# A change to a kernel

A Trainium2 kernel in raw Bass. Each change is traced through the code before it is run; then its result is given, and at the end why.

## The inputs

From the reference program:

~~~python
kernel_name = 'mk_flamingo_gated_d1_seqx_r8_5c1ed3'
~~~

The reference program's inputs, by name, type and shape:

~~~text
x: float32 [32, 128, 128]
ctx_1024: float32 [32, 128, 128]
mask_BxSxS2_bk1: bool [32, 128, 128]
g_xattn: float32 [1]
g_ffn: float32 [1]
L0_xattn_Wq: float32 [128, 128]
L0_xattn_bq: float32 [128]
L0_xattn_Wk: float32 [128, 128]
L0_xattn_bk: float32 [128]
L0_xattn_Wv: float32 [128, 128]
L0_xattn_bv: float32 [128]
L0_xattn_Wo: float32 [128, 128]
L0_xattn_bo: float32 [128]
L0_ffn_Wg: float32 [128, 8]
L0_ffn_bg: float32 [8]
L0_ffn_Wt: float32 [128, 1]
L0_ffn_bt: float32 [1]
L0_ffn_W1: float32 [8, 128, 512]
L0_ffn_b1: float32 [8, 512]
L0_ffn_W2: float32 [8, 512, 128]
L0_ffn_b2: float32 [8, 128]
~~~

## The kernel

This version passes the check below. Parts that the changes do not touch are left out, as marked.

~~~python
from contextlib import ExitStack
import concourse.bass as bass
from concourse import mybir
F32 = mybir.dt.float32
F32R = mybir.dt.float32r
BF16 = mybir.dt.bfloat16
U8 = mybir.dt.uint8
I32 = mybir.dt.int32
ALU = mybir.AluOpType
ACT = mybir.ActivationFunctionType
AX = mybir.AxisListType
P = 128
B, S, D = 32, 128, 128
H, HD = 16, 8
E, FF = 8, 512
TOK = B * S
GB = 2
GT = GB * S
NG = B // GB
SLABS, ROWS = 4, 4
COMBOS = 4
FC = FF // P
CH = E * FC
BT = 512
NB = TOK // BT
TPB = BT // P
LAG = 4
HBUF = 8
NGATE = E + 1
EPS = 1e-5
SCALE = float(HD) ** -0.5
MASKED = -(2.0 ** 126)
MAX_THRESHOLD = 0.125
NW = 2 * E
BANKS = [["merged", "p23", "x2T", "gate"],
         ["p01", "p67", "heads"],
         ["inputs", "wo", "p45", "v"]]
OF_CUR = {"heads"}
OF_PRV = {"merged", "wo", "x2T", "gate"}
def bank_of(what):
    return [what in order for order in BANKS].index(True)
# ... lines 42 to 58 left out
def gated_block(nc, a):
# ... lines 60 to 62 left out
    with ctx:
        def sb(name, shape, dt, stack=ctx):
            return stack.enter_context(nc.sbuf_tensor(name, shape, dt))
        def sem(name):
            return ctx.enter_context(nc.semaphore(name))
        x_all = sb("x_all", [P, B, D], F32)
# ... lines 69 to 72 left out
        b1_sb = sb("b1_sb", [P, CH], F32)
        b2_sb = sb("b2_sb", [P, E], F32)
        ident = sb("ident_sb", [P, P], F32)
        ident_b = sb("ident_b", [P, P], BF16)
        gates = sb("gates", [P, 2], F32)
        tanh_g = sb("tanh_g", [P, 2], F32)
        def sa(name, shape, dt):
            return sb(name, shape, dt, phase_a)
# ... lines 81 to 125 left out
        rstd2 = sa("rstd2", [P, GB], F32)
        x2n = sa("x2n", [P, GB, D], F32)
        x2T = sa("x2T_sb", [P, GT], F32)
        w_raw = sa("w_raw", [P, 512], F32)
        logits = sa("logits", [P, B, NGATE], F32)
        g_max = sa("g_max", [P, B], F32)
        g_exp = sa("g_exp", [P, B, E], F32)
        g_sum = sa("g_sum", [P, B], F32)
        g_thr = sa("g_thr", [P, B], F32)
        w_parts = sa("w_parts", [P, B, 3 * E], BF16)
        phase_a.close()
        def sbb(name, shape, dt):
            return sb(name, shape, dt, phase_b)
        expert_wT = sbb("expert_wT", [P, TOK], BF16)
        sel_words = sbb("sel_words", [P, E * P // 4], I32)
        sel = sbb("sel_b", [P, E, P], BF16)
        h_sb = sbb("h_sb", [P, HBUF, BT], F32)
        h_high = sbb("h_high", [P, HBUF, BT], F32R)
        h_low = sbb("h_low", [P, HBUF, BT], F32R)
        w_row = sbb("w_row", [P, 2, BT], F32)
        weighted = sbb("weighted", [P, 2, BT], F32)
        yT = sbb("yT", [P, BT], F32)
        y_out = sbb("y_out", [P, TPB, D], F32)
        phase_b.close()
        psum_a = ExitStack()
        scores = psum_a.enter_context(nc.psum_tensor("scores", [P, 4, 512], F32))
        misc = psum_a.enter_context(nc.psum_tensor("misc", [P, 3, 512], F32))
        heads = psum_a.enter_context(nc.psum_tensor("heads", [P, GB, GT], F32))
        psum_a.close()
        psum_b = ExitStack()
        ps_h = psum_b.enter_context(nc.psum_tensor("ps_h", [P, 4, BT], F32))
        ps_w = psum_b.enter_context(nc.psum_tensor("ps_w", [P, BT], F32))
        ps_t = psum_b.enter_context(nc.psum_tensor("ps_t", [P, TPB, D], F32))
        ps_y = psum_b.enter_context(nc.psum_tensor("ps_y", [P, 2, BT], F32))
        psum_b.close()
        psum_g = ExitStack()
        ps_wT = psum_g.enter_context(nc.psum_tensor("ps_wT", [P, 4, 1024], BF16))
        psum_g.close()
        x_in = sem("x_in")
        x_rest_in = sem("x_rest_in")
        waited = sem("waited")
        wts_early_in = sem("wts_early_in")
        wts_in = sem("wts_in")
        ctx_in = sem("ctx_in")
        mask_in = sem("mask_in")
        w_in = sem("w_in")
        sel_in = sem("sel_in")
        const_pool = sem("const_pool")
        const_act = sem("const_act")
        bias_low_done = sem("bias_low_done")
        qk_w_done = sem("qk_w_done")
        ln1_stats = sem("ln1_stats")
        ln1_aggr = sem("ln1_aggr")
        ln1_pool = sem("ln1_pool")
        ln1_done = sem("ln1_done")
        pad_done = sem("pad_done")
# ... lines 182 to 211 left out
        x2high_done = sem("x2high_done")
        x2low_done = sem("x2low_done")
        masknxt_done = sem("masknxt_done")
        maskcur_done = sem("maskcur_done")
        wsplit_high = sem("wsplit_high")
        wsplit_done = sem("wsplit_done")
        g_dve = sem("g_dve")
        g_act = sem("g_act")
        g_full = sem("g_full")
        wT_zeroed = sem("wT_zeroed")
        g_copied = sem("g_copied")
        sel_done = sem("sel_done")
        h_full = sem("h_full")
        h_done = sem("h_done")
        high2_done = sem("high2_done")
        low2_done = sem("low2_done")
        w2_done = sem("w2_done")
        wrow_full = sem("wrow_full")
        wrow_done = sem("wrow_done")
        weighted_done = sem("weighted_done")
        added = sem("added")
        t_full = sem("t_full")
        t_read = sem("t_read")
        y_stored = sem("y_stored")
        block = ctx.enter_context(nc.Block())
        N_WTS_EARLY = 7 * 16
        N_WTS = 7 * 16
        def settle(eng):
            eng.sem_inc(waited, 1)
        def misc_wait_full(eng, what, it):
            k = bank_of(what)
            eng.wait_ge(misc_full[k], fills(what, it))
        def misc_wait_read(eng, what, it):
            k = bank_of(what)
            eng.wait_ge(misc_read[k], fills(what, it))
        def misc_wait_free(eng, what, it):
            k = bank_of(what)
            n = fills(what, it)
            if not (isinstance(n, int) and n == 1):
                eng.wait_ge(misc_read[k], n - 1)
        def last_heads(it):
            prv, cur, nxt = it
            if nxt is None and cur is None:
                return fills("heads", (NG - 2, NG - 1, None))
            return fills("p01" if nxt is not None else "heads", it) - 1
        def wait_count(eng, s, n):
            if not (isinstance(n, int) and n <= 0):
                eng.wait_ge(s, n)
        def fill_of(group, b, s):
            return group * (GB * SLABS // 2) + (b * (SLABS // 2) + s // 2 + 1)
        def loop(eng, body):
            body(None, None, 0)
            body(None, 0, 1)
            body(0, 1, 2)
            with eng.Fori(2, NG - 1) as cur:
                body(cur - 1, cur, cur + 1)
            body(NG - 2, NG - 1, None)
            body(NG - 1, None, None)
        def wait_spare_loads(eng):
            eng.wait_ge(ctx_in, 16 * (NG + 1))
            eng.wait_ge(mask_in, 16 * (NG + 1))
            eng.wait_ge(w_in, 16 * (NG + 1))
        def loop_b(eng, body):
            body(0)
            body(1)
            with eng.Fori(2, NB) as g:
                body(g)
        @block.sync
        def _(sp):
# ... lines 281 to 338 left out
                    sp.dma_start(k_cur[:].bitcast(F32), k_stack[:].bitcast(F32)).then_inc(kcur_in, 16)
                    for r in range(ROWS):
                        rows = slice(32 * r, 32 * r + 24)
                        sp.dma_start(q_masked[rows, :, r, :].bitcast(F32), q_stack[rows, :, :].bitcast(F32)).then_inc(qm_in, 16)
                    sp.wait_ge(maskcur_done, nxt + 1)
                    settle(sp)
                    sp.dma_start(mask_words[:], mask_v[at]).then_inc(mask_in, 16)
            loop(sp, body)
            out_v = a["out"].rearrange("(g t p) d -> g p t d", p=P, t=TPB)
            with sp.Fori(0, NB) as g:
                sp.wait_ge(t_read, g + 1)
                settle(sp)
                sp.dma_start(out_v[g], y_out[:]).then_inc(y_stored, 16)
            sp.wait_ge(y_stored, 16 * NB)
        @block.gpsimd
        def _(pool):
            nc.gpsimd.memset(power[:], -0.5).then_inc(const_pool, 1)
            nc.gpsimd.memset(v_pad[:], 0.0).then_inc(const_pool, 1)
            pool.wait_ge(const_pool, 2)
            vv = v_pad[:].rearrange("p b (hh o) c -> p (b hh) o c", o=2)
            nc.gpsimd.memset(vv[:, :, 0, 8:16], 1.0).then_inc(const_pool, 1)
            nc.gpsimd.memset(vv[:, :, 1, 24:32], 1.0).then_inc(const_pool, 1)
            nc.gpsimd.memset(k_masked[:].bitcast(F32), 0.0).then_inc(pad_done, 1)
            def first_norm(n, lo, hi):
                pool.wait_ge(ln1_aggr, hi)
                nc.gpsimd.tensor_scalar(rstd[:, lo:hi], mean_var[:, lo:hi, 1], EPS, 1.0, ALU.add, ALU.mult).then_inc(ln1_pool, 1)
                pool.wait_ge(ln1_pool, 4 * n + 1)
                nc.gpsimd.tensor_tensor(rstd[:, lo:hi], rstd[:, lo:hi], power[:, lo:hi], ALU.pow).then_inc(ln1_pool, 1)
                pool.wait_ge(ln1_pool, 4 * n + 2)
                nc.gpsimd.tensor_tensor(shift[:, lo:hi], mean_var[:, lo:hi, 0], rstd[:, lo:hi], ALU.mult).then_inc(ln1_pool, 1)
                pool.wait_ge(ln1_pool, 4 * n + 3)
                nc.gpsimd.tensor_scalar(shift[:, lo:hi], shift[:, lo:hi], -1.0, 0.0, ALU.mult, ALU.add).then_inc(ln1_pool, 1)
                pool.wait_ge(ln1_pool, 4 * n + 4)
            first_norm(0, 0, 2 * GB)
            for b in range(GB):
                nc.gpsimd.tensor_scalar(xn[:, b, :], x_all[:, b, :], rstd[:, b:b + 1], shift[:, b:b + 1],
                                        ALU.mult, ALU.add).then_inc(xn_done, 1)
            pool.wait_ge(wts_in, N_WTS)
            pool.wait_ge(qk_w_done, 1)
            nc.gpsimd.tensor_scalar(bo_row[:], bo_row[:], tanh_g[:, 0:1], 0.0, ALU.mult, ALU.add).then_inc(const_pool, 1)
            def body(prv, cur, nxt):
                if nxt is not None:
                    if cur is not None:
                        last = {None: (None, None, 0), 0: (None, 0, 1)}.get(prv if prv is None or isinstance(prv, int) else "x")
                        k = bank_of("inputs")
                        pool.wait_ge(misc_full[k], fills("inputs", last) if last else (cur - 1) * len(BANKS[k]) + fills("inputs", (0, 0, 0)))
                        settle(pool)
                        ts = bass.ds(cur * GB + GB, GB)
# ... lines 387 to 390 left out
                        nc.gpsimd.tensor_tensor(xn[:], xn[:], shift[:, ts].unsqueeze(2).to_broadcast([P, GB, D]),
                                                ALU.add).then_inc(xn_done, GB)
                if cur is not None:
                    if prv is not None:
                        misc_wait_read(pool, "wo", (prv, cur, nxt))
                        settle(pool)
                    nc.gpsimd.tensor_tensor(x_biased[:], x_all[:, bass.ds(cur * GB, GB), :],
                                            bo_row[:].unsqueeze(1).to_broadcast([P, GB, D]), ALU.add).then_inc(biased_done, 1)
                if prv is not None:
                    pool.wait_ge(var2_done, prv + 1)
                    settle(pool)
                    nc.gpsimd.tensor_tensor(rstd2[:], rstd2[:], power[:, 0:GB], ALU.pow).then_inc(rstd2_done, 1)
                if nxt is not None:
                    if cur is not None:
# ... lines 405 to 407 left out
                    settle(pool)
                    nc.gpsimd.tensor_copy(mask_nxt[:], mask_words[:].bitcast(U8)).then_inc(masknxt_done, 1)
                    pool.wait_ge(w_in, 16 * nxt + 16)
                    settle(pool)
                    nc.gpsimd.tensor_copy(w_high[:, bass.ds(nxt, 1), :], w_raw[:]).then_inc(wsplit_high, 1)
                    pool.wait_ge(wsplit_high, nxt + 1)
                    settle(pool)
                    nc.gpsimd.tensor_tensor(w_low[:, bass.ds(nxt, 1), :], w_raw[:],
                                            w_high[:, bass.ds(nxt, 1), :].bitcast(F32), ALU.subtract).then_inc(wsplit_done, 1)
                    if cur is not None:
                        pool.wait_ge(scoresT_full[1], fill_of(cur, GB - 1, SLABS - 1))
                        settle(pool)
                    nc.gpsimd.tensor_copy(mask_cur[:], mask_words[:].bitcast(U8)).then_inc(maskcur_done, 1)
                if cur is not None and prv is None:
                    first_norm(1, 2 * GB, B)
                if prv is not None:
                    pool.wait_ge(x2high_done, prv + 1)
                    settle(pool)
                    nc.gpsimd.tensor_tensor(x2_low[:, bass.ds(prv * GT, GT)], x2T[:],
                                            x2_high[:, bass.ds(prv * GT, GT)].bitcast(F32), ALU.subtract).then_inc(x2low_done, 1)
            pool.wait_ge(const_pool, 5)
            loop(pool, body)
            wait_spare_loads(pool)
            pool.wait_ge(x2high_done, NG)
            nc.gpsimd.memset(expert_wT[:], 0.0).then_inc(wT_zeroed, 1)
            nc.gpsimd.dma_start(sel_words[:], a["sel"]).then_inc(sel_in, 16)
            pool.wait_ge(sel_in, 16)
            nc.gpsimd.tensor_copy(sel[:].rearrange("p e m -> p (e m)"), sel_words[:].bitcast(U8)).then_inc(sel_done, 1)
            def body_b(g):
                for e in range(1, E):
                    pool.wait_ge(weighted_done, g * E + (e + 1))
                    if e > 1:
                        pool.wait_ge(added, g * (E - 1) + (e - 1))
                    nc.gpsimd.tensor_tensor(yT[:], yT[:], weighted[:, e % 2, :], ALU.add).then_inc(added, 1)
            loop_b(pool, body_b)
        @block.scalar
        def _(act):
            act.wait_ge(wts_early_in, N_WTS_EARLY)
            nc.scalar.activation(tanh_g[:], gates[:], ACT.Tanh).then_inc(qk_w_done, 1)
            nc.scalar.activation(wqk_high[:, SLABS * P:], wqk_raw[:, SLABS * P:], ACT.Copy).then_inc(qk_w_done, 1)
            nc.scalar.activation(wqk_high[:, 0:SLABS * P], wqk_raw[:, 0:SLABS * P], ACT.Copy).then_inc(qk_w_done, 1)
            nc.scalar.activation(wv_high[:], wv_raw, ACT.Copy).then_inc(qk_w_done, 1)
            nc.scalar.activation(ident_b[:], ident[:], ACT.Copy).then_inc(const_act, 1)
            nc.scalar.activation(masked_ident[:], ident[:], ACT.Copy, scale=MASKED).then_inc(const_act, 1)
            def exp_slab(cur, b, s):
                act.wait_ge(scoresT_full[s % 2], fill_of(cur, b, s))
                wait_count(act, pv_done[s // 2], cur * GB + b)
                nc.scalar.activation(probs[:, s // 2, (s % 2) * 4 * S:(s % 2 + 1) * 4 * S], scores[:, s % 2, :],
                                     ACT.Exp, scale=SCALE).then_inc(scoresT_read[s % 2], 1)
            def body(prv, cur, nxt):
                it = (prv, cur, nxt)
                def parts(i):
                    what = f"p{i}{i + 1}"
                    misc_wait_full(act, what, it)
                    if i >= SLABS:
                        misc_wait_read(act, f"p{i - 4}{i - 3}", it)
                    for k in range(2):
                        nc.scalar.activation(part[:, (i + k) % 4, :], misc[:, bank_of(what), k * GT:(k + 1) * GT], ACT.Identity,
                                             scale=low_rows[:, i + k:i + k + 1],
                                             bias=bqk_low[:, i + k:i + k + 1]).then_inc(part_done, 1)
                if nxt is not None:
                    misc_wait_full(act, "inputs", it)
                    nc.scalar.activation(inT_high[:], misc[:, bank_of("inputs"), :], ACT.Copy).then_inc(high_done, 1)
                if prv is not None:
                    misc_wait_full(act, "merged", it)
                    nc.scalar.activation(mergedT[:], misc[:, bank_of("merged"), 0:GT], ACT.Copy).then_inc(misc_read[0], 1)
                if nxt is not None:
                    if cur is None:
                        act.wait_ge(bias_low_done, 1)
                    parts(0)
                if cur is not None:
                    act.wait_ge(max_full, cur + 1)
                    wait_count(act, max_in, cur * 16)
                    nc.scalar.activation(maxT[:], heads[0:2 * H, 0, :], ACT.Copy).then_inc(maxT_done, 1)
                if nxt is not None:
                    parts(2)
# ... lines 484 to 490 left out
                if prv is not None:
                    misc_wait_full(act, "x2T", it)
                    wait_count(act, x2low_done, prv)
                    nc.scalar.activation(x2T[:], misc[:, bank_of("x2T"), 0:GT], ACT.Copy).then_inc(misc_read[0], 1)
                if prv is not None:
                    misc_wait_read(act, "x2T", it)
                    nc.scalar.activation(x2_high[:, bass.ds(prv * GT, GT)], x2T[:], ACT.Copy).then_inc(x2high_done, 1)
                if cur is not None:
                    act.wait_ge(pv_done[1], cur * GB + GB)
                    nc.scalar.activation(headsT[:], heads[:], ACT.Copy).then_inc(headsT_done, 1)
            loop(act, body)
            act.wait_ge(g_dve, 2)
            nc.scalar.activation(g_exp[:], g_exp[:], ACT.Exp).then_inc(g_act, 1)
            nc.scalar.activation(g_thr[:], logits[:, :, E], ACT.Exp, scale=-1.0).then_inc(g_act, 1)
            act.wait_ge(wT_zeroed, 1)
            for q in range(4):
                act.wait_ge(g_full, q + 1)
                nc.scalar.activation(expert_wT[0:3 * E, 1024 * q:1024 * (q + 1)], ps_wT[0:3 * E, q, :], ACT.Copy).then_inc(g_copied, 1)
            wait_spare_loads(act)
            act.wait_ge(wts_in, N_WTS)
            def body_b(g):
                for j in range(CH):
                    e = j // FC
                    act.wait_ge(h_full, g * CH + (j + 1))
                    wait_count(act, low2_done, g * CH + (j - HBUF + 1))
                    nc.scalar.activation(h_sb[:, j % HBUF, :], ps_h[:, j % 4, :], ACT.Gelu_apprx_tanh,
                                         bias=b1_sb[:, j:j + 1]).then_inc(h_done, 1)
                    if j % FC == 2:
                        act.wait_ge(wrow_full, g * E + (e + 1))
                        wait_count(act, weighted_done, g * E + (e - 1))
                        nc.scalar.activation(w_row[:, e % 2, :], ps_w[:], ACT.Copy).then_inc(wrow_done, 1)
            loop_b(act, body_b)
        @block.vector
        def _(dve):
            def ln1(lo, hi):
                for t in range(lo, hi):
                    nc.vector.bn_stats(stats[:, t, :], x_all[:, t, :]).then_inc(ln1_stats, 1)
                for t in range(lo, hi):
                    dve.wait_ge(ln1_stats, t + 1)
                    nc.vector.bn_aggr(mean_var[:, t, :], stats[:, t, :]).then_inc(ln1_aggr, 1)
# ... lines 531 to 535 left out
            dve.wait_ge(qk_w_done, 4)
            nc.vector.tensor_tensor(wqk_low[:], wqk_raw, wqk_high[:].bitcast(F32), ALU.subtract).then_inc(qk_w_done, 1)
            nc.vector.tensor_tensor(wv_low[:], wv_raw, wv_high[:].bitcast(F32), ALU.subtract).then_inc(qk_w_done, 1)
            def max_slab(group, b, s):
                dve.wait_ge(scoresN_full[s % 2], fill_of(group, b, s))
                nc.vector.tensor_reduce(neg_max[:, b, ROWS * s:ROWS * s + ROWS],
                                        scores[:, 2 + s % 2, :].rearrange("p (r k) -> p r k", k=S),
                                        AX.X, ALU.max, negate=True).then_inc(scoresN_read[s % 2], 1)
            def body(prv, cur, nxt):
                it = (prv, cur, nxt)
                def stacks(i):
                    k = bank_of(f"p{i}{i + 1}")
                    dve.wait_ge(part_done, nxt * (2 * SLABS) + (i + 2))
                    for j in (i, i + 1):
                        dst = (k_stack if j < SLABS else q_stack)[:, j % SLABS, :]
                        ins = nc.vector.scalar_tensor_tensor(dst, misc[:, k, (j - i) * GT:(j - i + 1) * GT], bqk[:, j:j + 1],
                                                             part[:, j % 4, :].bitcast(F32), ALU.add, ALU.subtract)
                    ins.then_inc(misc_read[k], 1)
                if nxt is not None:
                    dve.wait_ge(high_done, nxt + 1)
                    nc.vector.tensor_tensor(inT_low[:], misc[:, bank_of("inputs"), :], inT_high[:].bitcast(F32),
                                            ALU.subtract).then_inc(misc_read[2], 1)
                if cur is not None:
                    max_slab(cur, 1, 2)
# ... lines 560 to 628 left out
            def second_norm_var(prv):
                for b in range(GB):
                    dve.wait_ge(stats2_done, prv * GB + (b + 1))
                    settle(dve)
                    nc.vector.bn_aggr(mean_var2[:, b, :], stats2[:, b, :]).then_inc(aggr2_done, 1)
                dve.wait_ge(aggr2_done, prv * GB + GB)
                nc.vector.tensor_scalar(rstd2[:], mean_var2[:, :, 1], EPS, None, ALU.add).then_inc(var2_done, 1)
            loop(dve, body)
            steps = [0]
            def step(ins):
                steps[0] += 1
                ins.then_inc(g_dve, 1)
                dve.wait_ge(g_dve, steps[0])
            wide = [P, B, E]
            V = nc.vector
# ... lines 644 to 651 left out
            step(V.reciprocal(g_thr[:], g_thr[:]))
            step(V.tensor_tensor(g_exp[:], g_exp[:], g_thr[:].unsqueeze(2).to_broadcast(wide), ALU.subtract))
            step(V.tensor_scalar(g_exp[:], g_exp[:], 0.0, None, ALU.max))
            step(V.tensor_reduce(g_sum[:], g_exp[:], AX.X, ALU.add))
            step(V.tensor_scalar(g_max[:], g_sum[:], 0.0, None, ALU.is_equal))
            step(V.tensor_tensor(g_sum[:], g_sum[:], g_max[:], ALU.add))
            step(V.reciprocal(g_sum[:], g_sum[:]))
            step(V.tensor_scalar(g_sum[:], g_sum[:], tanh_g[:, 1:2], None, ALU.mult))
            step(V.tensor_tensor(g_exp[:], g_exp[:], g_sum[:].unsqueeze(2).to_broadcast(wide), ALU.mult))
            for j in range(3):
                step(V.tensor_copy(w_parts[:, :, E * j:E * (j + 1)], g_exp[:]))
                if j < 2:
                    step(V.tensor_tensor(g_exp[:], g_exp[:], w_parts[:, :, E * j:E * (j + 1)], ALU.subtract))
            wait_spare_loads(dve)
            def finish(g):
                dve.wait_ge(t_full, g + 1)
                wait_count(dve, y_stored, g * 16)
                V.tensor_tensor(y_out[:], ps_t[:], x_all[:, bass.ds(g * TPB, TPB), :], ALU.add).then_inc(t_read, 1)
            def combine(g, e):
                dve.wait_ge(w2_done, g * CH + FC * (e + 1))
                dve.wait_ge(wrow_done, g * E + (e + 1))
                if e >= 2:
                    wait_count(dve, added, g * (E - 1) + (e - 2))
                elif e == 1:
                    wait_count(dve, added, g * (E - 1))
                else:
                    wait_count(dve, t_full, g)
                dst = yT[:] if e == 0 else weighted[:, e % 2, :]
                V.scalar_tensor_tensor(dst, ps_y[:, e % 2, :], b2_sb[:, e:e + 1], w_row[:, e % 2, :],
                                       ALU.add, ALU.mult).then_inc(weighted_done, 1)
            def body_b(g):
                def high(j):
                    dve.wait_ge(h_done, g * CH + (j + 1))
                    wait_count(dve, w2_done, g * CH + (j - HBUF + 1))
                    V.tensor_copy(h_high[:, j % HBUF, :], h_sb[:, j % HBUF, :]).then_inc(high2_done, 1)
                def low(j):
                    dve.wait_ge(high2_done, g * CH + (j + 1))
                    V.tensor_tensor(h_low[:, j % HBUF, :], h_sb[:, j % HBUF, :], h_high[:, j % HBUF, :].bitcast(F32),
                                    ALU.subtract).then_inc(low2_done, 1)
                high(0)
                for j in range(CH):
                    if j + 1 < CH:
                        high(j + 1)
                    low(j)
                    if j == 2 and not (isinstance(g, int) and g == 0):
                        finish(g - 1)
                    if j >= FC + LAG and j % FC == 0:
                        combine(g, (j - LAG) // FC - 1)
                for e in range((CH - LAG) // FC - 1, E):
                    combine(g, e)
            loop_b(dve, body_b)
            finish(NB - 1)
        @block.tensor
        def _(pe):
            mm = nc.tensor.matmul
            def body(prv, cur, nxt):
                it = (prv, cur, nxt)
                def turn(what, src, n=GB):
                    k = bank_of(what)
                    misc_wait_free(pe, what, it)
                    for b in range(n):
                        ins = nc.tensor.transpose(misc[:, k, b * S:(b + 1) * S], src(b), ident[:])
                    ins.then_inc(misc_full[k], 1)
                def project(i):
                    what = f"p{i}{i + 1}"
# ... lines 717 to 720 left out
                    for j in (i, i + 1):
# ... lines 722 to 726 left out
                        ins = mm(dst, wqk_low[:, cols], src_h, start=False, stop=True)
                    ins.then_inc(misc_full[k], 1)
                if nxt is not None:
                    pe.wait_ge(ctx_in, nxt * 16 + 16)
# ... lines 731 to 800 left out
                if nxt is not None:
                    misc_wait_free(pe, "v", it)
                    for b in range(GB):
# ... lines 804 to 807 left out
                        ins = mm(dst, h_, wv_low[:], start=False, stop=True)
                    ins.then_inc(misc_full[2], 1)
                if cur is not None:
                    values(cur, 1, 1)
# ... lines 812 to 814 left out
                if cur is not None:
                    misc_wait_free(pe, "heads", it)
                    pe.wait_ge(headsT_done, cur + 1)
                    for b in range(GB):
                        for k in range(2):
                            ins = nc.tensor.transpose(misc[:, bank_of("heads"), (2 * b + k) * P:(2 * b + k + 1) * P],
                                                      headsT[:, b, k * P:(k + 1) * P], ident[:])
                    ins.then_inc(misc_full[1], 1)
            def transposed(cur, b, s):
                wait_count(pe, scoresT_read[s % 2], fill_of(cur, b, s) - 1)
                dst = scores[:, s % 2, :].rearrange("p (r q) -> p r q", r=ROWS)
                mm(dst, k_cur[:, s, b * S:(b + 1) * S], q_masked[:, s, :, b * S:(b + 1) * S], start=True, stop=False)
                mm(dst, mask_cur[:, b, :], masked_ident[:].unsqueeze(1).to_broadcast([P, ROWS, P]),
                   start=False, stop=True).then_inc(scoresT_full[s % 2], 1)
            def natural(nxt, b, s):
                wait_count(pe, scoresN_read[s % 2], fill_of(nxt, b, s) - 1)
                dst = scores[:, 2 + s % 2, :].rearrange("p (r k) -> p r k", r=ROWS)
                mm(dst, q_stack[:, s, b * S:(b + 1) * S], k_masked[:, s, :, b * S:(b + 1) * S], start=True, stop=False)
                mm(dst, masked_ident[:], mask_nxt[:, b, :].unsqueeze(1).to_broadcast([P, ROWS, S]),
                   start=False, stop=True).then_inc(scoresN_full[s % 2], 1)
            def values(cur, b, k):
                for s in (2 * k, 2 * k + 1):
                    pe.wait_ge(scoresT_read[s % 2], fill_of(cur, b, s))
                if b == 0 and k == 0:
                    wait_count(pe, headsT_done, cur)
                for o in range(2):
                    for t in range(4):
                        hh = 2 * t + o
                        ins = mm(heads[32 * t:32 * t + 32, b, k * P:(k + 1) * P], v_pad[:, b, 8 * k + hh, :],
                                 probs[:, k, hh * S:(hh + 1) * S], start=(o == 0), stop=(o == 1))
                ins.then_inc(pv_done[k], 1)
            pe.wait_ge(wts_early_in, N_WTS_EARLY)
            pe.wait_ge(const_act, 2)
            loop(pe, body)
            pe.wait_ge(g_dve, 20)
            for q in range(4):
                for k in range(8):
                    ins = nc.tensor.transpose(ps_wT[0:3 * E, q, k * P:(k + 1) * P], w_parts[:, 8 * q + k, :], ident_b[:])
                ins.then_inc(g_full, 1)
            pe.wait_ge(g_copied, 4)
            pe.wait_ge(sel_done, 1)
            pe.wait_ge(wsplit_done, NW)
            pe.wait_ge(x2low_done, NG)
            pe.wait_ge(x2high_done, NG)
            def second(g, j):
                e, f = divmod(j, FC)
                if f == 0:
                    wait_count(pe, weighted_done, g * E + (e - 1) if e >= 2 else g * E)
                pe.wait_ge(high2_done, g * CH + (j + 1))
                pe.wait_ge(low2_done, g * CH + (j + 1))
                dst = ps_y[:, e % 2, :]
                cols = slice(f * P, (f + 1) * P)
                mm(dst, w_high[:, E + e, cols], h_high[:, j % HBUF, :], start=(f == 0), stop=False)
                mm(dst, w_high[:, E + e, cols], h_low[:, j % HBUF, :], start=False, stop=False)
                mm(dst, w_low[:, E + e, cols], h_high[:, j % HBUF, :], start=False, stop=(f == FC - 1)).then_inc(w2_done, 1)
            def untranspose(g):
                pe.wait_ge(added, (g + 1) * (E - 1))
                wait_count(pe, t_read, g)
                for t in range(TPB):
                    ins = nc.tensor.transpose(ps_t[:, t, :], yT[:, t * P:(t + 1) * P], ident[:])
                ins.then_inc(t_full, 1)
            def body_b(g):
                for j in range(CH):
                    e, f = divmod(j, FC)
                    wait_count(pe, h_done, g * CH + (j - 3) if j >= 4 else g * CH)
                    dst = ps_h[:, j % 4, :]
                    cols = slice(f * P, (f + 1) * P)
                    xh, xl = x2_high[:, bass.ds(g * BT, BT)], x2_low[:, bass.ds(g * BT, BT)]
                    mm(dst, w_high[:, e, cols], xh, start=True, stop=False)
                    mm(dst, w_high[:, e, cols], xl, start=False, stop=False)
                    mm(dst, w_low[:, e, cols], xh, start=False, stop=True).then_inc(h_full, 1)
                    if f == 1:
                        wait_count(pe, wrow_done, g * E + e)
                        mm(ps_w[:], sel[:, e, :], expert_wT[:, bass.ds(g * BT, BT)], start=True, stop=True).then_inc(wrow_full, 1)
                    if j == 2 and not (isinstance(g, int) and g == 0):
                        untranspose(g - 1)
                    if j >= LAG:
                        second(g, j - LAG)
                for j in range(CH - LAG, CH):
                    second(g, j)
            loop_b(pe, body_b)
            untranspose(NB - 1)
def kernel(**inputs):
# ... lines 898 to 901 left out
    def stack(w, axis_last):
        w = w.reshape(SLABS, ROWS, HD, axis_last)
        out = np.zeros((SLABS, ROWS, COMBOS, HD, axis_last), w.dtype)
        for c in range(3):
            out[:, :, c] = w
        return out.reshape(SLABS * P, axis_last)
    bq = stack(v["L0_xattn_bq"].reshape(D, 1), 1).reshape(SLABS, ROWS, COMBOS, HD)
    bk = stack(v["L0_xattn_bk"].reshape(D, 1), 1).reshape(SLABS, ROWS, COMBOS, HD)
    bk[:, 0, 3, 0:2] = 1.0
    low = np.zeros((2, SLABS, ROWS, COMBOS, HD), np.float32)
    low[0, :, :, 1] = 1.0
    low[1, :, :, 2] = 1.0
    sel = np.zeros((P, E, P), np.uint8)
    for e in range(E):
        for j in range(3):
            sel[E * j + e, e, :] = 1
    w2 = v["L0_ffn_W2"].reshape(E, FC, P, D).transpose(0, 2, 1, 3).reshape(E, P, FC * D)
    arrays = {
        "x": v["x"].reshape(TOK, D),
        "ctx": v["ctx_1024"].reshape(TOK, D),
        "mask": v["mask_BxSxS2_bk1"].view(np.int32),
        "wqk": np.concatenate([stack(v["L0_xattn_Wq"], D).T, stack(v["L0_xattn_Wk"], D).T], 1),
        "bqk": np.concatenate([bk.reshape(SLABS, P), bq.reshape(SLABS, P)], 0).T,
        "low_rows": low.reshape(2 * SLABS, P).T,
        "wvT": v["L0_xattn_Wv"].T,
        "woT": v["L0_xattn_Wo"].T,
        "bv": v["L0_xattn_bv"].reshape(1, D),
        "bo": v["L0_xattn_bo"].reshape(1, D),
        "g": np.concatenate([v["g_xattn"], v["g_ffn"]]).reshape(1, 2),
        "w_ffn": np.concatenate([v["L0_ffn_W1"], w2, w2[0:1]], 0),
        "b1": v["L0_ffn_b1"].reshape(CH, P).T,
        "b2": v["L0_ffn_b2"].T,
        "wg": np.concatenate([v["L0_ffn_Wg"], v["L0_ffn_Wt"]], 1),
        "bg": np.concatenate([v["L0_ffn_bg"], v["L0_ffn_bt"]]).reshape(1, NGATE),
        "ident": np.eye(P, dtype=np.float32),
        "sel": sel.reshape(P, E * P).view(np.int32),
    }
    arrays["ctx"] = np.concatenate([arrays["ctx"], arrays["ctx"][0:GT]], 0)
    arrays["mask"] = np.concatenate([arrays["mask"], arrays["mask"][0:GB]], 0)
    nc = bacc.Bacc("TRN2", target_bir_lowering=False, num_devices=1)
    feed, aps = {}, {}
    for name, arr in arrays.items():
        arr = np.ascontiguousarray(arr)
        feed[f"in_{name}"] = arr
        aps[name] = nc.dram_tensor(f"in_{name}", arr.shape, mybir.dt.from_np(arr.dtype), kind="ExternalInput").ap()
    aps["out"] = nc.dram_tensor("out_y", (TOK, D), F32, kind="ExternalOutput").ap()
# ... lines 948 to 951 left out
~~~

## The check

Each version is built for the chip and then run in the instruction-level simulator with its race detector on. The run must end, and the outputs must be finite and agree with the reference within bounds. A version can fail by a data race, a semaphore race, a deadlock, NaN or inf, wrong values, a read of memory that it has not written, or a refusal by the build. The simulator fills memory that was never written with NaN and refuses most reads of bytes that still belong to an earlier tile. The race detector takes semaphore waits and drains, with what follows from them, as order. Queue order serves between TensorE's matmuls and transposes, except in the row-tile case below; on another engine it does not order a compute instruction's write after an earlier compute instruction's read, whatever the distance. It also counts as data races, when nothing orders them, two engines on one PSUM bank and 32-partition quadrant, reads included; two matmuls from different row tiles of one tiling mode into one bank and quadrant; and two Pool instructions in which different Q7 cores both read or both write the same 16 partitions, the cores being counted from each operand's start partition. A wait on an engine's compute instruction covers its earlier compute instructions. Most reads of SBUF or PSUM bytes last written under another tensor's name are refused, padding included.

## Change 1, to the kernel above

~~~diff
--- before.py
+++ after.py
@@ -26,6 +26,7 @@
 TPB = BT // P
 LAG = 4
 HBUF = 8
+WBUF = 4
 NGATE = E + 1
 EPS = 1e-5
 SCALE = float(HD) ** -0.5
@@ -132,17 +133,14 @@
         g_exp = sa("g_exp", [P, B, E], F32)
         g_sum = sa("g_sum", [P, B], F32)
         g_thr = sa("g_thr", [P, B], F32)
-        w_parts = sa("w_parts", [P, B, 3 * E], BF16)
         phase_a.close()
         def sbb(name, shape, dt):
             return sb(name, shape, dt, phase_b)
-        expert_wT = sbb("expert_wT", [P, TOK], BF16)
-        sel_words = sbb("sel_words", [P, E * P // 4], I32)
-        sel = sbb("sel_b", [P, E, P], BF16)
+        expert_wT = sbb("expert_wT", [TPB * E, NB, P], F32)
         h_sb = sbb("h_sb", [P, HBUF, BT], F32)
         h_high = sbb("h_high", [P, HBUF, BT], F32R)
         h_low = sbb("h_low", [P, HBUF, BT], F32R)
-        w_row = sbb("w_row", [P, 2, BT], F32)
+        w_row = sbb("w_row", [P, WBUF, BT], F32)
         weighted = sbb("weighted", [P, 2, BT], F32)
         yT = sbb("yT", [P, BT], F32)
         y_out = sbb("y_out", [P, TPB, D], F32)
@@ -154,13 +152,10 @@
         psum_a.close()
         psum_b = ExitStack()
         ps_h = psum_b.enter_context(nc.psum_tensor("ps_h", [P, 4, BT], F32))
-        ps_w = psum_b.enter_context(nc.psum_tensor("ps_w", [P, BT], F32))
-        ps_t = psum_b.enter_context(nc.psum_tensor("ps_t", [P, TPB, D], F32))
+        ps_t = psum_b.enter_context(nc.psum_tensor("ps_t", [P, 2, TPB, D], F32))
         ps_y = psum_b.enter_context(nc.psum_tensor("ps_y", [P, 2, BT], F32))
         psum_b.close()
-        psum_g = ExitStack()
-        ps_wT = psum_g.enter_context(nc.psum_tensor("ps_wT", [P, 4, 1024], BF16))
-        psum_g.close()
+        w_dram = nc.dram_tensor("w_scratch", (E, NB, TPB, P), F32)
         x_in = sem("x_in")
         x_rest_in = sem("x_rest_in")
         waited = sem("waited")
@@ -169,7 +164,6 @@
         ctx_in = sem("ctx_in")
         mask_in = sem("mask_in")
         w_in = sem("w_in")
-        sel_in = sem("sel_in")
         const_pool = sem("const_pool")
         const_act = sem("const_act")
         bias_low_done = sem("bias_low_done")
@@ -218,16 +212,15 @@
         g_dve = sem("g_dve")
         g_act = sem("g_act")
         g_full = sem("g_full")
-        wT_zeroed = sem("wT_zeroed")
         g_copied = sem("g_copied")
-        sel_done = sem("sel_done")
+        w_stored = sem("w_stored")
         h_full = sem("h_full")
         h_done = sem("h_done")
-        high2_done = sem("high2_done")
+        high_even = sem("high_even")
+        high_odd = sem("high_odd")
         low2_done = sem("low2_done")
         w2_done = sem("w2_done")
-        wrow_full = sem("wrow_full")
-        wrow_done = sem("wrow_done")
+        wrow_in = sem("wrow_in")
         weighted_done = sem("weighted_done")
         added = sem("added")
         t_full = sem("t_full")
@@ -345,10 +338,25 @@
                     sp.dma_start(mask_words[:], mask_v[at]).then_inc(mask_in, 16)
             loop(sp, body)
             out_v = a["out"].rearrange("(g t p) d -> g p t d", p=P, t=TPB)
-            with sp.Fori(0, NB) as g:
-                sp.wait_ge(t_read, g + 1)
-                settle(sp)
-                sp.dma_start(out_v[g], y_out[:]).then_inc(y_stored, 16)
+            sp.wait_ge(g_copied, 2)
+            settle(sp)
+            for t in range(TPB):
+                sp.dma_start(w_dram[:, :, t, :], expert_wT[t * E:(t + 1) * E, :, :]).then_inc(w_stored, 16)
+            sp.wait_ge(w_stored, 16 * TPB)
+            def body_b(g):
+                for e in range(E):
+                    wait_count(sp, weighted_done, g * E + (e - WBUF + 1))
+                    settle(sp)
+                    sp.dma_start(w_row[:, e % WBUF, :],
+                                 w_dram[e, bass.ds(g, 1), :, :].rearrange("g t p -> g (t p)").partition_broadcast(P)).then_inc(wrow_in, 16)
+                    if e == WBUF and not (isinstance(g, int) and g == 0):
+                        sp.wait_ge(t_read, g)
+                        settle(sp)
+                        sp.dma_start(out_v[bass.ds(g - 1, 1)].rearrange("g p t d -> (g p) t d"), y_out[:]).then_inc(y_stored, 16)
+            loop_b(sp, body_b)
+            sp.wait_ge(t_read, NB)
+            settle(sp)
+            sp.dma_start(out_v[NB - 1], y_out[:]).then_inc(y_stored, 16)
             sp.wait_ge(y_stored, 16 * NB)
         @block.gpsimd
         def _(pool):
@@ -429,10 +437,6 @@
             loop(pool, body)
             wait_spare_loads(pool)
             pool.wait_ge(x2high_done, NG)
-            nc.gpsimd.memset(expert_wT[:], 0.0).then_inc(wT_zeroed, 1)
-            nc.gpsimd.dma_start(sel_words[:], a["sel"]).then_inc(sel_in, 16)
-            pool.wait_ge(sel_in, 16)
-            nc.gpsimd.tensor_copy(sel[:].rearrange("p e m -> p (e m)"), sel_words[:].bitcast(U8)).then_inc(sel_done, 1)
             def body_b(g):
                 for e in range(1, E):
                     pool.wait_ge(weighted_done, g * E + (e + 1))
@@ -502,23 +506,21 @@
             act.wait_ge(g_dve, 2)
             nc.scalar.activation(g_exp[:], g_exp[:], ACT.Exp).then_inc(g_act, 1)
             nc.scalar.activation(g_thr[:], logits[:, :, E], ACT.Exp, scale=-1.0).then_inc(g_act, 1)
-            act.wait_ge(wT_zeroed, 1)
-            for q in range(4):
+            for q in range(2):
                 act.wait_ge(g_full, q + 1)
-                nc.scalar.activation(expert_wT[0:3 * E, 1024 * q:1024 * (q + 1)], ps_wT[0:3 * E, q, :], ACT.Copy).then_inc(g_copied, 1)
+                nc.scalar.activation(expert_wT[:, 4 * q:4 * (q + 1), :], ps_t[0:TPB * E, q, :, :], ACT.Copy).then_inc(g_copied, 1)
             wait_spare_loads(act)
             act.wait_ge(wts_in, N_WTS)
             def body_b(g):
                 for j in range(CH):
-                    e = j // FC
                     act.wait_ge(h_full, g * CH + (j + 1))
                     wait_count(act, low2_done, g * CH + (j - HBUF + 1))
                     nc.scalar.activation(h_sb[:, j % HBUF, :], ps_h[:, j % 4, :], ACT.Gelu_apprx_tanh,
                                          bias=b1_sb[:, j:j + 1]).then_inc(h_done, 1)
-                    if j % FC == 2:
-                        act.wait_ge(wrow_full, g * E + (e + 1))
-                        wait_count(act, weighted_done, g * E + (e - 1))
-                        nc.scalar.activation(w_row[:, e % 2, :], ps_w[:], ACT.Copy).then_inc(wrow_done, 1)
+                    if j % 2 == 0:
+                        wait_count(act, w2_done, g * CH + (j - HBUF + 1))
+                        nc.scalar.activation(h_high[:, j % HBUF, :], ps_h[:, j % 4, :], ACT.Gelu_apprx_tanh,
+                                             bias=b1_sb[:, j:j + 1]).then_inc(high_even, 1)
             loop_b(act, body_b)
         @block.vector
         def _(dve):
@@ -658,18 +660,14 @@
             step(V.reciprocal(g_sum[:], g_sum[:]))
             step(V.tensor_scalar(g_sum[:], g_sum[:], tanh_g[:, 1:2], None, ALU.mult))
             step(V.tensor_tensor(g_exp[:], g_exp[:], g_sum[:].unsqueeze(2).to_broadcast(wide), ALU.mult))
-            for j in range(3):
-                step(V.tensor_copy(w_parts[:, :, E * j:E * (j + 1)], g_exp[:]))
-                if j < 2:
-                    step(V.tensor_tensor(g_exp[:], g_exp[:], w_parts[:, :, E * j:E * (j + 1)], ALU.subtract))
             wait_spare_loads(dve)
             def finish(g):
                 dve.wait_ge(t_full, g + 1)
                 wait_count(dve, y_stored, g * 16)
-                V.tensor_tensor(y_out[:], ps_t[:], x_all[:, bass.ds(g * TPB, TPB), :], ALU.add).then_inc(t_read, 1)
+                V.tensor_tensor(y_out[:], ps_t[:, 0, :, :], x_all[:, bass.ds(g * TPB, TPB), :], ALU.add).then_inc(t_read, 1)
             def combine(g, e):
                 dve.wait_ge(w2_done, g * CH + FC * (e + 1))
-                dve.wait_ge(wrow_done, g * E + (e + 1))
+                dve.wait_ge(wrow_in, g * (E * 16) + 16 * (e + 1))
                 if e >= 2:
                     wait_count(dve, added, g * (E - 1) + (e - 2))
                 elif e == 1:
@@ -677,22 +675,21 @@
                 else:
                     wait_count(dve, t_full, g)
                 dst = yT[:] if e == 0 else weighted[:, e % 2, :]
-                V.scalar_tensor_tensor(dst, ps_y[:, e % 2, :], b2_sb[:, e:e + 1], w_row[:, e % 2, :],
+                V.scalar_tensor_tensor(dst, ps_y[:, e % 2, :], b2_sb[:, e:e + 1], w_row[:, e % WBUF, :],
                                        ALU.add, ALU.mult).then_inc(weighted_done, 1)
             def body_b(g):
                 def high(j):
                     dve.wait_ge(h_done, g * CH + (j + 1))
                     wait_count(dve, w2_done, g * CH + (j - HBUF + 1))
-                    V.tensor_copy(h_high[:, j % HBUF, :], h_sb[:, j % HBUF, :]).then_inc(high2_done, 1)
+                    V.tensor_copy(h_high[:, j % HBUF, :], h_sb[:, j % HBUF, :]).then_inc(high_odd, 1)
                 def low(j):
-                    dve.wait_ge(high2_done, g * CH + (j + 1))
+                    dve.wait_ge(high_odd if j % 2 else high_even, g * (CH // 2) + (j // 2 + 1))
                     V.tensor_tensor(h_low[:, j % HBUF, :], h_sb[:, j % HBUF, :], h_high[:, j % HBUF, :].bitcast(F32),
                                     ALU.subtract).then_inc(low2_done, 1)
-                high(0)
-                for j in range(CH):
-                    if j + 1 < CH:
-                        high(j + 1)
+                for j in range(0, CH, 2):
+                    high(j + 1)
                     low(j)
+                    low(j + 1)
                     if j == 2 and not (isinstance(g, int) and g == 0):
                         finish(g - 1)
                     if j >= FC + LAG and j % FC == 0:
@@ -846,13 +843,12 @@
             pe.wait_ge(wts_early_in, N_WTS_EARLY)
             pe.wait_ge(const_act, 2)
             loop(pe, body)
-            pe.wait_ge(g_dve, 20)
-            for q in range(4):
-                for k in range(8):
-                    ins = nc.tensor.transpose(ps_wT[0:3 * E, q, k * P:(k + 1) * P], w_parts[:, 8 * q + k, :], ident_b[:])
+            pe.wait_ge(g_dve, 15)
+            for q in range(2):
+                for k in range(4):
+                    tiles = g_exp[:, (4 * q + k) * TPB:(4 * q + k + 1) * TPB, :].rearrange("p t e -> p (t e)")
+                    ins = nc.tensor.transpose(ps_t[0:TPB * E, q, k, :], tiles, ident[:])
                 ins.then_inc(g_full, 1)
-            pe.wait_ge(g_copied, 4)
-            pe.wait_ge(sel_done, 1)
             pe.wait_ge(wsplit_done, NW)
             pe.wait_ge(x2low_done, NG)
             pe.wait_ge(x2high_done, NG)
@@ -860,7 +856,7 @@
                 e, f = divmod(j, FC)
                 if f == 0:
                     wait_count(pe, weighted_done, g * E + (e - 1) if e >= 2 else g * E)
-                pe.wait_ge(high2_done, g * CH + (j + 1))
+                pe.wait_ge(high_odd if j % 2 else high_even, g * (CH // 2) + (j // 2 + 1))
                 pe.wait_ge(low2_done, g * CH + (j + 1))
                 dst = ps_y[:, e % 2, :]
                 cols = slice(f * P, (f + 1) * P)
@@ -871,21 +867,20 @@
                 pe.wait_ge(added, (g + 1) * (E - 1))
                 wait_count(pe, t_read, g)
                 for t in range(TPB):
-                    ins = nc.tensor.transpose(ps_t[:, t, :], yT[:, t * P:(t + 1) * P], ident[:])
+                    ins = nc.tensor.transpose(ps_t[:, 0, t, :], yT[:, t * P:(t + 1) * P], ident[:])
                 ins.then_inc(t_full, 1)
             def body_b(g):
                 for j in range(CH):
                     e, f = divmod(j, FC)
                     wait_count(pe, h_done, g * CH + (j - 3) if j >= 4 else g * CH)
+                    if j % 2 == 0:
+                        wait_count(pe, high_even, g * (CH // 2) + (j - 4) // 2 + 1 if j >= 4 else g * (CH // 2))
                     dst = ps_h[:, j % 4, :]
                     cols = slice(f * P, (f + 1) * P)
                     xh, xl = x2_high[:, bass.ds(g * BT, BT)], x2_low[:, bass.ds(g * BT, BT)]
                     mm(dst, w_high[:, e, cols], xh, start=True, stop=False)
                     mm(dst, w_high[:, e, cols], xl, start=False, stop=False)
                     mm(dst, w_low[:, e, cols], xh, start=False, stop=True).then_inc(h_full, 1)
-                    if f == 1:
-                        wait_count(pe, wrow_done, g * E + e)
-                        mm(ps_w[:], sel[:, e, :], expert_wT[:, bass.ds(g * BT, BT)], start=True, stop=True).then_inc(wrow_full, 1)
                     if j == 2 and not (isinstance(g, int) and g == 0):
                         untranspose(g - 1)
                     if j >= LAG:
@@ -911,10 +906,6 @@
     low = np.zeros((2, SLABS, ROWS, COMBOS, HD), np.float32)
     low[0, :, :, 1] = 1.0
     low[1, :, :, 2] = 1.0
-    sel = np.zeros((P, E, P), np.uint8)
-    for e in range(E):
-        for j in range(3):
-            sel[E * j + e, e, :] = 1
     w2 = v["L0_ffn_W2"].reshape(E, FC, P, D).transpose(0, 2, 1, 3).reshape(E, P, FC * D)
     arrays = {
         "x": v["x"].reshape(TOK, D),
@@ -934,7 +925,6 @@
         "wg": np.concatenate([v["L0_ffn_Wg"], v["L0_ffn_Wt"]], 1),
         "bg": np.concatenate([v["L0_ffn_bg"], v["L0_ffn_bt"]]).reshape(1, NGATE),
         "ident": np.eye(P, dtype=np.float32),
-        "sel": sel.reshape(P, E * P).view(np.int32),
     }
     arrays["ctx"] = np.concatenate([arrays["ctx"], arrays["ctx"][0:GT]], 0)
     arrays["mask"] = np.concatenate([arrays["mask"], arrays["mask"][0:GB]], 0)
~~~

### Trace

1. Hunks in order.
 - `WBUF = 4` is new.
 - SBUF: `w_parts`, `sel_words`, `sel` go. `expert_wT` becomes `[32, 8, 128]` F32, and `w_row` goes from 2 to 4 slots.
 - PSUM: `ps_w` and `ps_wT` go, `ps_t` gets two banks. DRAM `w_scratch` `(8, 8, 4, 128)` is new.
 - Semaphores: `sel_in`, `wT_zeroed`, `sel_done`, `wrow_full`, `wrow_done`, `high2_done` go. `w_stored`, `wrow_in`, `high_even`, `high_odd` come.
 - SP: four stores to `w_dram`, then a `body_b` of broadcast loads into `w_row` and delayed output stores.
 - Pool: the memset and `sel` work go.
 - ACT: two copies from `ps_t`. Even `j` gets a second Gelu into `h_high`. The `w_row` copy goes.
 - DVE: the split steps go, `high` runs on odd `j` only, and `combine` waits on `wrow_in`.
 - PE: 8 fp32 transposes of `g_exp`, new waits, and no `ps_w` matmul.
 - Host: `sel` goes.

2. Space. `expert_wT` falls from 8 to 4 KiB per partition, `w_row` rises from 4 to 8 KiB, and `sel` (2 KiB) with `sel_words` (1 KiB) goes. Phase B shrinks, and so does phase A. PSUM phase B is 4 + 2 + 2 = 8 banks, a full fit.

3. Step count. The passing code waited for `g_dve` 20. The removed loop made 3 copies and 2 subtracts, so 20 - 5 = 15, which is `pe.wait_ge(g_dve, 15)`. The last counted step is the final multiply into `g_exp`, the data the transposes read.

4. Transposes. For q=0, k=0 the source is tiles 0..3, 4 × 8 = 32 columns, landing in `ps_t[0:32, 0, 0, :]`. Row `t*8+e` is tile t, expert e, and `k` with `q` gives block `4q+k`. Four outputs of 128 fp32 fill one 2 KiB bank, and fp32 in and out match. ACT copies bank q to blocks 4q..4q+3, so all 32 × 8 × 128 elements of `expert_wT` are written under that name. The stores take `expert_wT[t*E:(t+1)*E]` as (e, g, p) into `w_dram[:, :, t, :]`, and the load of `w_dram[e, g]` gives 512 tokens in order. Values are right.

5. Does removing PE's `g_copied` wait let it overwrite `ps_t` too soon? `ps_h` is on banks 0..3 and `ps_t` on 4 and 5, so the next write to `ps_t` is `untranspose(0)`, inside PE's body 1. It waits for `added` 7, which needs `weighted_done`, hence `w2_done` and the seconds' `low2_done`, which needs `h_done`. ACT's copies precede those Gelus, and a wait on an engine's compute instruction covers its earlier compute instructions. Closed.

6. `ps_h` reuse. At j=4 PE waits `h_done` 1 and `high_even` (4-4)/2+1 = 1, both reads of slot 0. At j=6: `h_done` 3, `high_even` 2. At j=0 of g=1: `h_done` 32, `high_even` 16. Odd j has one reader, covered by `h_done`.

7. `h_high` reuse. ACT at j=8 waits `w2_done` 1, PE's last read of slot 0. DVE's `low(0)` read of that slot is covered too, since `low2_done` 1 was awaited by `second(0)` and by ACT's own wait for `h_sb`. DVE's `high(9)` waits `w2_done` 2. `low(j)` needs `high_even` or `high_odd` at j//2+1: j=0 gives 1, j=1 gives 1, j=31 gives 16. Every element is written before it is read.

8. Does the pairwise DVE loop block? At j=8 DVE needs `h_done` 10, so PE must pass iteration 8, whose `second(4)` needs `low2_done` 5 and `weighted_done` 0. DVE's `low(4)` ran at its j=4 trip. PE's iteration 12 does `second(8)`, e=2, needing `weighted_done` 1. That is `combine(0,0)` at DVE's j=8, which needs `w2_done` 4 from iteration 7. At j=12, `combine(0,1)` needs `w2_done` 8 from iteration 11. No cycle.

9. SP store order. In body g at e=4 SP waits `t_read` g, raised by `finish(g-1)` at DVE's j=2. `finish(g)` waits `y_stored` 16*g, the store of g-1, issued in body g. The last store follows `t_read` 8. No cycle, and `y_out` is not rewritten early.

10. `w_stored`. Four stores share it, but the only wait is `16 * TPB` = 64, the total. No partial count is used, and `w_dram` is fully written before the first load.

11. `w_row` reuse. Load e at g waits `weighted_done >= g*8 + e - 3`. At e=4, g=0 that is 1, which is `combine(0,0)`, the reader of slot 0. At g=1, e=0 it is 5, `combine(0,4)`, again slot 0. The slot's old reader is covered.

12. Is the arrival of each load told apart? At g=0, e=0,1,2,3 the counts are -3, -2, -1, 0. `wait_count` emits nothing for these, so SP issues four loads back to back, all with `.then_inc(wrow_in, 16)`. DVE's `combine(0, 0)` then runs `dve.wait_ge(wrow_in, g * (E * 16) + 16 * (e + 1))`, that is 16, while up to 64 can arrive from loads 0..3. Increments of loads 1, 2 or 3 can help meet 16 before load 0 has landed. `combine(0,1)` at 32 has the same trouble.

13. Does the queue order close that? All four are on SP. The Trainium skill's DMA page says completion is not FIFO per issuing engine, and that two DMAs in flight on one semaphore can satisfy a count before the earlier one has fully landed; it asks for one semaphore per in-flight slot. Nothing in SP's loop waits on `wrow_in` between loads. In steady state load e waits only for combine e-4, so loads e-3..e can still be in flight together. The ambiguity is on every schedule, as it lies in the program's order.

14. Phase overlay. `expert_wT` is now written by ACT after `g_full` only. Formerly `wT_zeroed` put that after Pool's `wait_spare_loads` and `x2high_done`; now `wait_spare_loads(act)` comes after the copies. SP's first four loads into `w_row` likewise have no `wait_spare_loads` ahead of them. Whether a spare-load buffer sits under those bytes depends on the phase A tensors in lines 81 to 125, left out. A data race is possible there, not shown.

15. Operand shape. `partition_broadcast(P)` on a `[1, 512]` pattern may keep a size-1 dim. `w_low[:, bass.ds(nxt, 1), :]` against `w_raw[:]` shows such a dim tolerated on a compute instruction; for a DMA the printed lines do not settle it.

16. Weighing. Values, counts and slots hold. The fault on the printed lines is `wrow_in`: one semaphore for four loads in flight, with waits at each 16, which different increments can meet. The same gap leaves the `w_row` read unordered after its load, but the wait itself is what is ambiguous. The overlay race of step 14 is second, resting on unseen placement. Forecast: refused as a semaphore race at the `wrow_in` waits.

Verdict before the run: it fails with a semaphore race (chance of passing: 8 in 100).

### Result

The version failed with a semaphore race.

~~~text
SemaphoreRace: DVE (I-1933) waits for semaphore $174 wrow_in >= 16, which can be met by SP (I-245) (incremented it to 16) and also by SP (I-251) (incremented it to 64): on hardware the wait may pass after either.
~~~

## Trying a fix

Steps 12 and 13 found this fault. The wait `wrow_in >= 16` is `combine(0, 0)` on DVE; SP's increments to 16 and 64 fit the first and fourth of the loads issued together. Each `w_row` slot needs its own semaphore. `w_stored`, awaited only at its total, needs none.

~~~diff
--- before.py
+++ after.py
@@ -221,5 +221,5 @@
         low2_done = sem("low2_done")
         w2_done = sem("w2_done")
-        wrow_in = sem("wrow_in")
+        wrow_in = [sem(f"wrow_in{k}") for k in range(WBUF)]
         weighted_done = sem("weighted_done")
         added = sem("added")
@@ -349,5 +349,5 @@
                     settle(sp)
                     sp.dma_start(w_row[:, e % WBUF, :],
-                                 w_dram[e, bass.ds(g, 1), :, :].rearrange("g t p -> g (t p)").partition_broadcast(P)).then_inc(wrow_in, 16)
+                                 w_dram[e, bass.ds(g, 1), :, :].rearrange("g t p -> g (t p)").partition_broadcast(P)).then_inc(wrow_in[e % WBUF], 16)
                     if e == WBUF and not (isinstance(g, int) and g == 0):
                         sp.wait_ge(t_read, g)
@@ -668,5 +668,5 @@
             def combine(g, e):
                 dve.wait_ge(w2_done, g * CH + FC * (e + 1))
-                dve.wait_ge(wrow_in, g * (E * 16) + 16 * (e + 1))
+                dve.wait_ge(wrow_in[e % WBUF], g * (E // WBUF * 16) + 16 * (e // WBUF + 1))
                 if e >= 2:
                     wait_count(dve, added, g * (E - 1) + (e - 2))
~~~

Each slot gets two loads per group, so its count is 32g + 16 for `e < 4` and 32g + 32 after. SP reissues a slot only after `weighted_done` shows its previous combine, which waited for that slot's previous load. One load per semaphore is thus in flight. Three more semaphores are needed, one net against the passing kernel. The main risk is step 14: `expert_wT` or `w_row` may overlay an unfinished spare load, on lines left out. Chance of passing: 66 in 100.

The patched version passed the check.

The pass confirms the fix: each partial wait on the loads now counts one slot's semaphore, and the detector found no other fault, though the patched version was not run on a chip. It cures the fault and gives up nothing of the change: up to four loads can still be in flight, with no wait added. The forecast's overlay risk rested on left-out lines, and no race appeared there. The printed lines show no other place to mend.

## Why change 1 failed

The deciding rule is in the Trainium skill's DMA page: DMAs in flight on one semaphore can fill a count before an earlier one has landed, so each in-flight slot needs its own. Before the change, ACT's in-order copies raised `wrow_done`, one at a time, so a partial count named one copy.

The hazard is not only the checker's: by that page `combine` could read stale or unwritten parts of `w_row` on trn2. The version was not run on a chip.

The trace in hindsight. Steps 12 and 13 decided it, and both hold.

The counts recomputed agree: `g_dve` 20 - 5 = 15, `h_done` 32 and `high_even` 16 at g=1, `weighted_done` 5 for slot 0 at g=1.

Step 14 rested on left-out lines, and step 15 left the `partition_broadcast(P)` operand open. The patched version keeps the ACT copies before `wait_spare_loads(act)` and the same broadcast source, and passed the check; so the checker found neither a race there nor an illegal operand.

To carry over. When a compute copy into a rotating buffer is replaced by DMA loads, count how many loads can be in flight at each of the consumer's waits, in steady state as well as at the start. If a wait is for a partial count and a load that it does not count can raise the same semaphore, with its increment ordered neither after the wait nor after the increments that the wait counts, give each slot in flight its own semaphore or order the later load. A semaphore per slot keeps the loads in flight together.
